# A change to a kernel

A Trainium2 kernel in Tile for eight cores. Each change is traced through the code before it is run; then its result is given, and at the end why.

## The inputs

From the reference program:

~~~python
kernel_name = 'mk_cond_seq_d4_seqx_r4_68aaa9'
~~~

The reference program's inputs, by name, type and shape, before any split over the cores:

~~~text
x: bfloat16 [16, 256, 256]
cond_256: bfloat16 [16, 64]
fside_BxS_0: bfloat16 [16, 256]
L0_cond_Wd: bfloat16 [128, 256]
L0_cond_bd: bfloat16 [128]
L0_cond_Wu: bfloat16 [256, 128]
L0_cond_bu: bfloat16 [256]
L0_cond_Wdd: bfloat16 [32768, 64]
L0_cond_bdd: bfloat16 [32768]
L0_cond_Wdu: bfloat16 [32768, 64]
L0_cond_bdu: bfloat16 [32768]
L1_cond_weight: bfloat16 [256]
L1_cond_bias: bfloat16 [256]
L1_cond_lin_w: bfloat16 [256, 64]
L1_cond_lin_b: bfloat16 [256]
L2_cond_W_t1: bfloat16 [256, 64]
L2_cond_b_t1: bfloat16 [256]
L2_cond_W_t2: bfloat16 [256, 256]
L2_cond_b_t2: bfloat16 [256]
L2_cond_W_c: bfloat16 [1536, 256]
L2_cond_b_c: bfloat16 [1536]
L2_cond_W_qkv: bfloat16 [768, 256]
L2_cond_b_qkv: bfloat16 [768]
L2_cond_W_o: bfloat16 [256, 256]
L2_cond_b_o: bfloat16 [256]
L2_cond_W_f1: bfloat16 [1024, 256]
L2_cond_b_f1: bfloat16 [1024]
L2_cond_W_f2: bfloat16 [256, 1024]
L2_cond_b_f2: bfloat16 [256]
L3_cond_norm_w: bfloat16 [256, 64]
L3_cond_up_w: bfloat16 [2048, 256]
L3_cond_down_w: bfloat16 [256, 1024]
~~~

## The kernel

This version passes the check below.

~~~python
from concourse import mybir
import concourse.bass as bass
from concourse.masks import make_identity
BF = mybir.dt.bfloat16
F32 = mybir.dt.float32
F16 = mybir.dt.float16
I32 = mybir.dt.int32
U16 = mybir.dt.uint16
AF = mybir.ActivationFunctionType
OP = mybir.AluOpType
AX = mybir.AxisListType
SH = ("core_a", "core_b", "hbm")
GROUPS = [list(range(8))]
SHIFT = 44.0
def input_shard_spec():
    return {
        "x": (SH, None, None),
        "L0_cond_Wdd": (SH, None),
        "L0_cond_Wdu": (SH, None),
    }
def _n(ap):
    n = 1
    for d in ap.shape[1:]:
        n *= d
    return n
def _esize(ap):
    return 4 if ap.dtype in (F32, I32) else 2
class Rec:
    HOP = 0.13
    def __init__(self, nc):
        self.nc = nc
        self.ops = []
        self.acc = {}
        self.free = {}
        self.now = 0.0
        self.direct = False
        self.cols = {}
        self.probe = None
        self.fill = None
        self.cls = None
        self.vector = _Eng(self, "vector")
        self.scalar = _Eng(self, "scalar")
        self.gpsimd = _Eng(self, "gpsimd")
        self.tensor = _Eng(self, "tensor")
    def _span(self, ap):
        row, sz = ap.ap[0][0], _esize(ap)
        if not isinstance(ap.offset, int):
            return ap.tensor.name, 0, 1 << 20
        lo = (ap.offset % row) if row else ap.offset
        hi = lo + sum(st * (n - 1) for st, n in ap.ap[1:]) + 1
        lo, hi = lo * sz, hi * sz
        if ap.tensor.name.startswith("ps_"):
            return ap.tensor.name, 0, 4096
        return ap.tensor.name, lo, hi
    def add(self, eng, dur, fn, reads, writes, after=()):
        if self.direct:
            return fn()
        if self.probe is not None:
            self.probe.append((eng, dur, fn))
            return 0
        i = len(self.ops)
        deps = {j for j in after if isinstance(j, int)}
        for ap, wr in [(a, False) for a in reads] + [(a, True) for a in writes]:
            name, lo, hi = self._span(ap)
            lst = self.acc.setdefault(name, [])
            keep = []
            for e in lst:
                l, h, j, w = e
                if l < hi and lo < h and (w or wr) and j != i:
                    deps.add(j)
                    if wr and lo <= l and h <= hi and j != i:
                        continue
                keep.append(e)
            keep.append((lo, hi, i, wr))
            self.acc[name] = keep
        self.ops.append(dict(e=eng, d=dur, fn=fn, deps=deps, end=None, done=False))
        if eng == "tensor":
            k = reads[0].shape[0]
            self.ops[i]["cols"] = (_n(writes[0]), 0.25 if k == 32 else k / 128.0)
            size = lambda n: 32 if n <= 32 else 64 if n <= 64 else 128
            self.ops[i]["cls"] = (size(k), size(writes[0].shape[0]))
            self.ops[i]["names"] = {a.tensor.name for a in writes}
        return i
    def pick(self, *calls):
        if self.direct:
            return calls[0]()
        i = calls[0]()
        o = self.ops[i]
        o["alt"] = [(o["e"], o["d"], o["fn"])]
        for c in calls[1:]:
            self.probe = []
            c()
            o["alt"].append(tuple(self.probe[0]))
            self.probe = None
        return i
    def arrive(self, ap, t):
        i = self.add("dma", 0.0, None, [], [ap])
        self.ops[i]["end"] = t
        self.ops[i]["done"] = True
    def _pe(self, t, cols, rows):
        w = int(t / 3.413)
        self.cols[w] = self.cols.get(w, 0) + cols * rows
        d = cols * (0.000513 if self.cols.get(w - 1, 0) >= 3060 else 0.000833)
        return max(0.027, d * (0.5 if rows < 0.5 else 1.0))
    def _enough(self, t):
        return self.cols.get(int(t / 3.413), 0) >= 3300
    def flush(self):
        ops = self.ops
        todo = [i for i, o in enumerate(ops) if not o["done"]]
        succ = {i: [] for i in todo}
        left = {}
        for i in todo:
            left[i] = 0
            for j in ops[i]["deps"]:
                if not ops[j]["done"]:
                    succ[j].append(i)
                    left[i] += 1
        prio = {}
        for i in reversed(todo):
            o = ops[i]
            prio[i] = o["d"] + max((prio[k] + (self.HOP if ops[k]["e"] != o["e"] else 0.03) for k in succ[i]), default=0.0)
        ready = [i for i in todo if left[i] == 0]
        while ready:
            best = None
            for i in ready:
                o = ops[i]
                if "rt" not in o:
                    o["rt"] = max((ops[j]["end"] + (self.HOP if ops[j]["e"] not in (o["e"], "dma") else 0.0) for j in o["deps"]), default=0.0)
                if "alt" in o:
                    o["e"], o["d"], o["fn"] = min(o["alt"], key=lambda a: max(o["rt"], self.free.get(a[0], 0.0)) + a[1])
                st = max(o["rt"], self.free.get(o["e"], 0.0) + (0.1 if o.get("cls") != self.cls and "cls" in o else 0.0))
                key = (round(st / 0.06), -prio[i], i)
                if best is None or key < best[0]:
                    best = (key, i, st)
            _, i, st = best
            o = ops[i]
            ready.remove(i)
            if o["e"] == "tensor":
                if self.fill is not None and self.fill[0].tensor.name in o["names"]:
                    self.fill = None
                while self.fill is not None and st - self.free["tensor"] > 0.35 and not self._enough(self.free["tensor"]):
                    self.fill[1]()
                    self.free["tensor"] += self._pe(self.free["tensor"], 512, 1.0)
                st = max(st, self.free["tensor"])
                self.cls = o["cls"]
                o["d"] = self._pe(st, *o["cols"])
            o["end"] = st + o["d"]
            o["done"] = True
            self.free[o["e"]] = o["end"]
            o["fn"]()
            for k in succ[i]:
                left[k] -= 1
                if left[k] == 0:
                    ready.append(k)
class _Eng:
    PE_COL = 0.00056
    def __init__(self, rec, name):
        self.rec, self.name = rec, name
    def __getattr__(self, op):
        def call(*args, after=(), **kw):
            real = getattr(getattr(self.rec.nc, self.name), op)
            isap = lambda a: type(a).__name__ == "AP"
            writes = [a for a in (args[0], kw.get("accum_out")) if isap(a)]
            reads = [a for a in args[1:] if isap(a)] + [v for k, v in kw.items() if isap(v) and k != "accum_out"]
            if op == "matmul" and not kw["start"]:
                pass
            return self.rec.add(self.name, self._dur(op, args, kw, writes, reads), lambda: real(*args, **kw), reads, writes, after)
        return call
    def _dur(self, op, args, kw, writes, reads):
        ps = any(a.tensor.name.startswith("ps_") for a in reads)
        big = [a for a in reads + writes if _n(a) > 1] or writes
        n = max(_n(a) for a in ([writes[0]] + reads[:1]))
        scal = sum(1 for a in reads[1:] if _n(a) == 1)
        if self.name == "tensor":
            k = reads[0].shape[0] if op == "matmul" else 128
            n = _n(writes[0])
            if op == "matmul" and k == 32:
                return max(0.027, n * self.PE_COL * 0.5)
            return max(0.027, n * self.PE_COL)
        if self.name == "scalar":
            return n / 1200.0 + (0.052 if ps else 0.094) + 0.094 * scal + (0.094 if "accum_out" in kw else 0)
        if self.name == "vector":
            two = all(_esize(a) == 2 for a in big)
            f = 1.0
            if not ps and op in ("tensor_scalar", "tensor_copy", "memset"):
                f = 4.0 if two else 2.0
            elif not ps and op == "tensor_tensor" and two:
                f = 2.0
            return max(0.066, n / f / 960.0 + 0.065 + 0.06 * scal)
        if op == "tensor_tensor":
            if args[3:4] == (mybir.AluOpType.pow,):
                return 0.664
            return max(0.1, n * 0.00245 if n < 1000 else n * 0.00196)
        return max(0.1, n * 0.00117)
def bc(ap, axis, n):
    shape = list(ap.shape)
    shape[axis] = n
    return ap.broadcast_to(shape)
def kernel(tc, ins, outs):
    nc = tc.nc
    out = outs[0]
    with tc.sbuf_pool(name="cst", bufs=1) as C, tc.sbuf_pool(name="alt", bufs=2) as W, tc.psum_pool(
        name="psp", bufs=1
    ) as PP:
        rec = Rec(nc)
        V, A, G, P = rec.vector, rec.scalar, rec.gpsimd, rec.tensor
        count = [0]
        def T(shape, dt=BF, name="t"):
            if rec.direct:
                n = 1
                for d in shape[1:]:
                    n *= d
                return W.tile(shape, dt, name=f"d_{n}_{dt}".replace(".", "_"), bufs=8 if n <= 8 else 2)
            count[0] += 1
            return C.tile(shape, dt, name=f"{name}_{count[0]}")
        big = [PP.tile([128, 2, 512], F32, name=f"ps_big{i}") for i in range(2)]
        acc = [PP.tile([128, 512], F32, name=f"ps_acc{i}") for i in range(2)]
        mmt = [PP.tile([128, 512], F32, name=f"ps_mm{i}") for i in range(2)]
        turn = [0]
        def mm(dt=F32):
            turn[0] += 1
            t = mmt[turn[0] % 2][:]
            return t if dt == F32 else t.bitcast(dt)
        def bank(i, dt=F32):
            t = big[i // 2][:, i % 2]
            return t if dt == F32 else t.bitcast(dt)
        order = tc.manual_schedule()
        order.__enter__()
        zer = T([128, 512])
        nc.vector.memset(zer[:], 0.0)
        ident = T([128, 128], name="ident")
        make_identity(nc, ident[:])
        for i in range(7):
            nc.tensor.matmul(big[1][:, i % 2], zer[:, 0:128], zer[:], start=True, stop=True)
        warm = T([1, 2], F32)
        nc.vector.memset(warm[:], 0.0)
        r1 = lambda ap: ap.rearrange("(o n) -> o n", o=1)
        def load(eng, t, ap, at):
            eng.dma_start(t, ap)
            rec.arrive(t, at)
        blk = [T([128, 4096], name="blk") for _ in range(2)]
        wddn = blk[0][:, 0:2048].rearrange("p (h j c) -> p h j c", h=2, j=8)
        wdun = blk[0][:, 2048:4096].rearrange("p (h j c) -> p h j c", h=2, j=8)
        tbuf = T([128, 2048], name="tbuf")
        condn = T([16, 64])
        w3 = T([128, 3, 2, 64])
        wt2 = T([128, 2, 256])
        col = lambda k: ins[k].rearrange("(t p) c -> p t c", p=128)
        load(nc.scalar, condn[:], ins["cond_256"][:, :], 3.6)
        load(nc.scalar, w3[:, 1], col("L2_cond_W_t1"), 4.8)
        load(nc.scalar, wt2[:], col("L2_cond_W_t2"), 6.0)
        nc.scalar.activation(warm[:, 1:2], warm[:, 0:1], AF.Tanh)
        pid_s = nc.scalar.partition_id()
        for t_, k, at in ((wddn, "L0_cond_Wdd", (3.8, 4.8)), (wdun, "L0_cond_Wdu", (5.7, 6.8))):
            v = ins[k].rearrange("(p h j two) c -> p h j (two c)", p=128, h=2, two=2)
            for h in range(2):
                load(nc.sync, t_[:, h], v[:, h], at[h])
        fsn = T([128, 256])
        nc.vector.memset(fsn[:], 0.0)
        wcn = T([128, 2, 256])
        nc.vector.memset(wcn[64:128, 1], 0.0)
        rowa = tbuf[0:1, :]
        nc.vector.memset(tbuf[:], 0.0)
        pid_g = nc.gpsimd.partition_id()
        load(nc.gpsimd, rowa[:, 0:256], r1(ins["L2_cond_b_t1"]), 5.6)
        load(nc.gpsimd, fsn[0:16, :], ins["fside_BxS_0"][:, :], 6.8)
        load(nc.gpsimd, rowa[:, 256:512], r1(ins["L2_cond_b_t2"]), 7.6)
        load(nc.gpsimd, wcn[:, 0], ins["L2_cond_W_c"][bass.ds(pid_g * 128, 128), :], 8.2)
        load(nc.gpsimd, wcn[0:64, 1], ins["L2_cond_W_c"][bass.ds(pid_g * 64 + 1024, 64), :], 8.6)
        load(nc.gpsimd, rowa[:, 512:2048], r1(ins["L2_cond_b_c"]), 9.0)
        xt = T([128, 2, 2, 256])
        load(nc.sync, xt[:], ins["x"].rearrange("b (p t) d -> p b t d", p=128), 7.6)
        wdn = T([128, 256])
        bddn = T([128, 256])
        wun = T([128, 2, 128])
        bdun = T([128, 2, 128])
        load(nc.sync, wdn[:], ins["L0_cond_Wd"][:, :], 7.8)
        load(nc.sync, bddn[:], ins["L0_cond_bdd"].rearrange("(n d) -> n d", n=128), 8.0)
        load(nc.sync, wun[:], ins["L0_cond_Wu"].rearrange("(t p) n -> p t n", p=128), 8.6)
        load(nc.sync, bdun[:], ins["L0_cond_bdu"].rearrange("(t p n) -> p t n", p=128, n=128), 9.1)
        load(nc.sync, w3[:, 0], col("L1_cond_lin_w"), 9.3)
        load(nc.sync, w3[:, 2], col("L3_cond_norm_w"), 9.5)
        vec = T([128, 128])
        rows = T([128, 256 * 4])
        nc.vector.memset(vec[:], 0.0)
        nc.vector.memset(rows[:], 0.0)
        lnw = T([128, 256])
        lnb = T([128, 256])
        ro = {}
        at = 0
        for k, n, when in (("L0_cond_bu", 256, 9.4), ("L1_cond_lin_b", 256, 9.5), ("L2_cond_b_o", 256, 11.1),
                           ("L2_cond_b_f2", 256, 11.6)):
            ro[k] = at
            load(nc.gpsimd, rows[0:1, at:at + n], r1(ins[k]), when)
            at += n
            if k == "L1_cond_lin_b":
                load(nc.gpsimd, vec[0:6, :], ins["L2_cond_b_qkv"].rearrange("(n p) -> n p", p=128), 9.5)
                load(nc.gpsimd, vec[6:7, :], r1(ins["L0_cond_bd"]), 9.6)
                load(nc.gpsimd, vec[7:15, :], ins["L2_cond_b_f1"].rearrange("(n p) -> n p", p=128), 10.0)
                load(nc.gpsimd, lnw[:], bc(r1(ins["L1_cond_weight"]), 0, 128), 10.2)
                load(nc.gpsimd, lnb[:], bc(r1(ins["L1_cond_bias"]), 0, 128), 10.8)
        def row(k, a=0, n=256):
            return rows[:, ro[k] + a:ro[k] + a + n]
        rec.free.update(scalar=3.6, vector=0.3, gpsimd=9.6, tensor=3.4)
        def const(shape, dt, v, name="k"):
            t = T(shape, dt, name)
            V.memset(t[:], v)
            return t
        ones = const([128, 128], BF, 0.0)
        V.memset(ones[0:1, :], 1.0)
        onesb = const([128, 128], BF, 1.0)
        onef = const([128, 1], F32, 1.0)
        c256 = const([128, 1], BF, 1.0 / 256.0)
        shift = const([128, 1], F32, -SHIFT)
        mhalf = const([128, 2], F32, -0.5)
        snd = T([128, 8, 68], F32, name="snd")
        rcv = T([128, 8, 68], F32, name="rcv")
        sv = snd[:].bitcast(BF)[:, :, 0:128].rearrange("p s (w b k) -> p w s b k", w=2, b=2)
        V.memset(snd[64:128, :, 66:68], 0.0)
        par = T([128, 2], F32)
        idv = ident[:].rearrange("p (w two i) -> p two w i", two=2, i=16)
        for i in range(2):
            V.tensor_reduce(par[:, i:i + 1], idv[:, i], axis=AX.XY, op=OP.add)
        V.tensor_scalar(par[:], par[:], 0.25, None, OP.mult)
        identh = T([128, 128], F16)
        V.tensor_copy(identh[:], ident[:])
        def tr(out_, in_, idt=None):
            k = in_.shape[0]
            P.transpose(out_, in_, (idt or ident)[0:k, 0:k])
        condT = T([128, 16])
        p = mm(BF)
        tr(p[0:64, 0:16], condn[:])
        tr(p[64:128, 0:16], condn[:])
        V.tensor_copy(condT[:], p[:, 0:16])
        condB = const([128, 2, 16], BF, 0.0)
        for t in range(2):
            V.tensor_copy(condB[64 * t:64 * t + 64, t], p[64 * t:64 * t + 64, 0:16])
        cT = T([128, 2, 2])
        A.activation(cT[:], condB[:, :, bass.ds(pid_s * 2, 2)], AF.Copy)
        wddT = blk[1][:, 0:2048].rearrange("p (n d j) -> p n d j", n=16, d=8)
        wduT = blk[1][:, 2048:4096].rearrange("p (n d j) -> p n d j", n=32, d=4)
        def hyperT(src, dst, vw, h, dve, b):
            p = b.bitcast(BF).rearrange("p (j c) -> p j c", j=8)
            for j in range(8):
                tr(p[:, j], src[:, h, j])
            o_ = dst.rearrange("p n d j -> p j n d")[:, h * 8:(h + 1) * 8]
            i_ = p.rearrange(vw, n=dst.shape[1])
            if dve:
                V.tensor_copy(o_, i_)
            else:
                A.activation(o_, i_, AF.Copy)
        def silu2(o, z):
            th = T([128, 32], F32)
            A.activation(th[:], z, AF.Tanh, scale=0.5)
            V.scalar_tensor_tensor(o, th[:], 1.0, z, OP.add, OP.mult)
        w3T = T([128, 3, 128])
        hyperT(wddn, wddT, "p j (n d) -> p j n d", 0, False, bank(0))
        p = mm(BF)
        tr(p[:, 0:128], w3[:, 1].rearrange("p t c -> p (t c)"))
        V.tensor_copy(w3T[:, 1], p[:, 0:128])
        hyperT(wddn, wddT, "p j (n d) -> p j n d", 1, True, bank(2))
        s1 = T([128, 2, 16])
        z = mm()
        P.matmul(z[:, 0:32], w3T[:, 1], condB[:].rearrange("p t b -> p (t b)"), start=True, stop=False)
        for t in range(2):
            P.matmul(z[:, t * 16:t * 16 + 16], tbuf[:, t * 128:(t + 1) * 128], ones[:, 0:16], start=False, stop=t == 1)
        silu2(s1[:].rearrange("p t b -> p (t b)"), z[:, 0:32])
        hyperT(wdun, wduT, "p j (n d) -> p j n d", 0, True, acc[0][:])
        wt2T = T([128, 2, 256])
        p = mm(BF)
        for t in range(2):
            for k in range(2):
                tr(p[:, k * 256 + t * 128:k * 256 + (t + 1) * 128], wt2[:, t, k * 128:(k + 1) * 128])
        V.tensor_scalar(wt2T[:].rearrange("p k d -> p (k d)"), p[:, 0:512], 0.5, None, OP.mult)
        s2 = T([128, 2, 16])
        z2 = mm()
        for t in range(2):
            c = slice(t * 16, t * 16 + 16)
            for k in range(2):
                P.matmul(z2[:, c], wt2T[:, k, t * 128:(t + 1) * 128], s1[:, k], start=k == 0, stop=False)
            P.matmul(z2[:, c], fsn[:, t * 128:(t + 1) * 128], ident[:, 0:16], start=False, stop=False)
            P.matmul(z2[:, c], tbuf[:, 256 + t * 128:256 + (t + 1) * 128], ones[:, 0:16], start=False, stop=True)
        silu2(s2[:].rearrange("p t b -> p (t b)"), z2[:, 0:32])
        hyperT(wdun, wduT, "p j (n d) -> p j n d", 1, False, acc[1][:])
        for n in range(16):
            for t in range(2):
                c0 = ((n % 2) * 8 + n // 2) * 16
                P.matmul(bank(2 * t)[:, c0:c0 + 16], wddT[64 * t:64 * t + 64, n].rearrange("p d j -> p (d j)"),
                         condT[64 * t:64 * t + 64, :], start=True, stop=True, tile_position=(64 * t, 0))
        for t in range(2):
            V.tensor_scalar(sv[:, 0, :, :, 16 * t:16 * t + 16], bank(2 * t)[:, 0:256].rearrange("p (k s b) -> p s b k", s=8, b=2),
                            0.1, None, OP.mult)
        hu = acc[0]
        for dd in range(32):
            for t in range(2):
                P.matmul(hu[64 * t:64 * t + 64, dd * 16:dd * 16 + 16], wduT[64 * t:64 * t + 64, dd].rearrange("p d j -> p (d j)"),
                         condT[64 * t:64 * t + 64, :], start=True, stop=True, tile_position=(64 * t, 64 * t))
        A.activation(sv[:, 1], hu[:].rearrange("p (k s b) -> p s b k", s=8, b=2), AF.Copy, scale=0.1)
        wcT = T([128, 2, 256])
        p = mm(BF)
        for k in range(2):
            tr(p[:, k * 256:k * 256 + 128], wcn[:, 0, k * 128:(k + 1) * 128])
            tr(p[:, k * 256 + 128:k * 256 + 256], wcn[:, 1, k * 128:(k + 1) * 128])
        V.tensor_scalar(wcT[:].rearrange("p k d -> p (k d)"), p[:, 0:512], 0.5, None, OP.mult)
        bcc = const([128, 256], BF, 0.0)
        A.activation(bcc[:, 0:128], tbuf[:, bass.ds(pid_s * 128 + 512, 128)], AF.Copy)
        A.activation(bcc[:, 128:192], tbuf[:, bass.ds(pid_s * 64 + 1536, 64)], AF.Copy)
        z = mm()
        for i in range(2):
            for k in range(2):
                P.matmul(z[:, i * 16:i * 16 + 16], wcT[:, k, i * 128:i * 128 + 128], s2[:, k], start=k == 0, stop=False)
            P.matmul(z[:, i * 16:i * 16 + 16], bcc[:, i * 128:i * 128 + 128], ones[:, 0:16], start=False, stop=True)
        V.tensor_copy(snd[:, :, 64:66], z[:, 0:16].rearrange("p (s b) -> p s b", b=2))
        V.tensor_copy(snd[0:64, :, 66:68], z[0:64, 16:32].rearrange("p (s b) -> p s b", b=2))
        xT = T([128, 2, 2, 2, 128])
        for b in range(2):
            p = (acc[1][:] if b == 0 else bank(2)).bitcast(BF)[:, 0:512].rearrange("p (t u c) -> p t u c", t=2, u=2)
            for tt in range(2):
                for t in range(2):
                    tr(p[:, t, tt], xt[:, b, tt, t::2])
            if b == 0:
                V.tensor_copy(xT[:, :, b], p)
            else:
                A.activation(xT[:, :, b], p, AF.Copy)
        bsd = T([128, 256])
        V.scalar_tensor_tensor(bsd[:], bddn[:], 0.1, wdn[:], OP.mult, OP.add)
        bsu = T([128, 2, 128])
        for t in range(2):
            V.scalar_tensor_tensor(bsu[:, t].rearrange("p (u n) -> p n u", u=2), bdun[:, t].rearrange("p (n u) -> p n u", u=2),
                                   0.1, wun[:, t].rearrange("p (n u) -> p n u", u=2), OP.mult, OP.add)
        bsdT = T([128, 2, 128])
        bsuT = T([128, 256])
        p = bank(0, BF)
        for t in range(2):
            tr(p[:, t * 128:(t + 1) * 128], bsd[:, t::2])
            tr(p[:, 256 + t * 128:256 + (t + 1) * 128], bsu[:, t])
        V.tensor_copy(bsdT[:].rearrange("p t (u n) -> p t n u", u=2), p[:, 0:256].rearrange("p (t n u) -> p t n u", t=2, u=2))
        A.activation(bsuT[:], p[:, 256:512], AF.Copy)
        vecs = T([128, 128])
        G.tensor_copy(vecs[:].rearrange("p (t i) -> p i t", t=2), vec[:].rearrange("p (i t) -> p i t", t=2))
        p = mm(BF)
        tr(p[:, 0:128], vec[:])
        tr(p[:, 128:256], vecs[:])
        vT = T([128, 15], F32)
        V.tensor_copy(vT[:], p[:, 0:15])
        bvT = T([128, 2])
        V.tensor_copy(bvT[:], p[:, 4:6])
        bdT = T([128, 1], F32)
        V.tensor_copy(bdT[:], p[:, 134:135])
        bq1 = T([128, 2], F32)
        V.tensor_scalar(bq1[:], vT[:, 0:2], par[:, 1:2], None, OP.mult)
        p = mm(BF)
        for i, c in ((0, 0), (1, 2)):
            tr(p[:, i * 128:(i + 1) * 128], w3[:, c].rearrange("p t c -> p (t c)"))
        A.activation(w3T[:, 0::2], p[:, 0:256].rearrange("p (i d) -> p i d", i=2), AF.Copy)
        p = mm()
        for b in range(2):
            for t in range(2):
                P.matmul(p[:, b * 256 + t * 128:b * 256 + (t + 1) * 128], bc(cT[:, t, b:b + 1], 1, 128), w3T[:, 0], start=b + t == 0, stop=False)
        P.matmul(p, ones[:], bc(row("L1_cond_lin_b").unsqueeze(1), 1, 2), start=False, stop=True)
        tb = T([128, 2, 256])
        A.activation(tb[:].rearrange("p b d -> p (b d)"), p, AF.Tanh)
        sc3 = T([128, 2, 2], F32)
        p = mm()
        P.matmul(p[:, 0:4], w3T[:, 2], cT[:].rearrange("p t b -> p (t b)"), start=True, stop=True)
        V.tensor_scalar(sc3[:].rearrange("p t b -> p (t b)"), p[:, 0:4], 1.0, None, OP.add)
        w2 = T([128, 256])
        V.tensor_tensor(w2[:], lnw[:], lnw[:], OP.mult)
        rec.flush()
        sent = max(rec.ops[i]["end"] for lo, hi, i, w in rec.acc[snd.name if hasattr(snd, "name") else snd[:].tensor.name] if w)
        with tc.collective(replica_groups=GROUPS, shared_outs=[rcv[:]], sems=1) as cc:
            (s,) = cc.sems
            cc.remote_dma_broadcast_einops(rcv[:], snd[:], remote_sem=s, rearrange="R p S f -> S p R f")
            cc.wait_inc(s, 16, acquire=[rcv[:]])
        rv = rcv[:].bitcast(BF)[:, :, 0:128].rearrange("p r (w b k) -> p w b r k", w=2, b=2)
        got = sent + 2.2
        rec.arrive(rcv[:], got)
        rec.free["gpsimd"] = sent + 0.3
        rec.fill = (big[1][:], lambda: nc.tensor.matmul(big[1][:, 1], zer[:, 0:128], zer[:], start=True, stop=True))
        def gcol(c, b):
            return rcv[:, c, 64 + b:65 + b]
        def wT(key, at):
            o_, i_ = ins[key].shape
            t = T([128, i_ // 128, o_], name="wT")
            nc.sync.dma_start_transpose(t[:], ins[key][:, :])
            rec.arrive(t[:], got + at)
            return t
        wqkvT = wT("L2_cond_W_qkv", 4.1)
        woT = wT("L2_cond_W_o", 4.9)
        wf1T = wT("L2_cond_W_f1", 7.4)
        wf2T = wT("L2_cond_W_f2", 9.4)
        wdT = wT("L3_cond_down_w", 11.5)
        wupT = wT("L3_cond_up_w", 15.4)
        lb2 = T([128, 256], F32)
        G.tensor_tensor(lb2[:], lnw[:], lnb[:], OP.mult)
        G.tensor_tensor(lb2[:], lb2[:], lnb[:], OP.add)
        cc1 = T([128, 2, 256])
        for b in range(2):
            tb2 = T([128, 256], F32)
            G.tensor_tensor(tb2[:], tb[:, b], lnw[:], OP.mult)
            G.tensor_tensor(cc1[:, b], tb2[:], lb2[:], OP.add)
        va = T([128, 2, 2, 16, 17])
        G.memset(va[:, 0], 1.0)
        G.memset(va[:, 1], 1.0)
        def rstd(var, n, eps, scale=None):
            v = T([128, n], F32)
            r = T([128, n], F32)
            if scale is None:
                V.tensor_scalar(v[:], var, eps, None, OP.add)
            else:
                V.tensor_scalar(v[:], var, scale, eps, OP.mult, OP.add)
            G.tensor_tensor(r[:], v[:], mhalf[:, 0:n], OP.pow)
            return r
        def stats(mv, src):
            st = T([128, 6], F32)
            V.bn_stats(st[:], src)
            V.bn_aggr(mv, st[:])
        wdb = T([128, 2, 2, 128])
        y = T([128, 2, 2, 256])
        hT = T([128, 2, 2, 2, 128])
        qm = T([128, 2, 2, 2, 256])
        kT = T([128, 2, 2, 256])
        def normT(src, mv, rs, g, dst, b, split):
            n = T([128, 2, 256])
            q = mm(BF)[:, 0:512].rearrange("p (k t c) -> p k t c", k=2, t=2)
            for tt in range(2):
                V.tensor_scalar(n[:, tt], src[:, tt], mv[:, tt, 0:1], rs[tt][:], OP.subtract, OP.mult)
                for k in range(2):
                    tr(q[:, k, tt], n[:, tt, k * 128:(k + 1) * 128])
            for k in range(2):
                i_ = q[:, k].rearrange("p t c -> p (t c)")
                if k == 0 or not split:
                    V.tensor_scalar(dst[:, k], i_, gcol(g + k, b), gcol(g + 2 + k, b), OP.mult, OP.add)
                else:
                    A.activation(dst[:, k], i_, AF.Identity, bias=gcol(g + 2 + k, b), scale=gcol(g + k, b))
            return n
        def lift(b):
            for t in range(2):
                V.tensor_tensor(wdb[:, b, t].rearrange("p (u r n) -> p u r n", u=2, r=8),
                                rv[:, 0, b, :, t * 16:(t + 1) * 16].rearrange("p r (u n) -> p u r n", u=2),
                                bsdT[:, t].rearrange("p (u r n) -> p u r n", u=2, r=8), OP.add)
            dn = mm()[:, 0:256]
            for t in range(2):
                P.matmul(dn, wdb[:, b, t], xT[:, t, b], start=t == 0, stop=t == 1)
            dnr = T([128, 256])
            A.activation(dnr[:], dn, AF.Relu, bias=bdT[:])
            x0 = acc[b][:].rearrange("p (t d) -> p t d", t=2)
            mv = T([128, 2, 2], F32)
            t1 = T([128, 2, 256], F32)
            P.matmul(x0, ident[:], xt[:, b], start=True, stop=False)
            P.matmul(x0, ones[:], bc(row("L0_cond_bu").unsqueeze(1), 1, 2), start=False, stop=False)
            for tt in range(2):
                P.matmul(x0[:, tt], dnr[:, tt * 128:(tt + 1) * 128], bsuT[:], start=False, stop=False)
                P.matmul(x0[:, tt], dnr[:, tt * 128:(tt + 1) * 128], rv[:, 1, b], start=False, stop=tt == 1)
            for tt in range(2):
                stats(mv[:, tt], x0[:, tt])
            r = rstd(mv[:, :, 1], 2, 1e-5)
            mv2 = T([128, 2, 2], F32)
            for tt in range(2):
                V.scalar_tensor_tensor(t1[:, tt], x0[:, tt], mv[:, tt, 0:1], w2[:], OP.subtract, OP.mult)
            rs = []
            for tt in range(2):
                V.scalar_tensor_tensor(y[:, b, tt], t1[:, tt], r[:, tt:tt + 1], cc1[:, b], OP.mult, OP.add)
                stats(mv2[:, tt], y[:, b, tt])
                rs.append(rstd(mv2[:, tt, 1:2], 1, 1e-5))
            return mv2, rs
        def qkv(b, mv2, rs):
            n = normT(y[:, b], mv2, rs, 0, hT[:, :, b].rearrange("p k t c -> p k (t c)"), b, b == 0)
            p = mm()
            for k in range(2):
                for tt in range(2):
                    P.matmul(p[:, k:k + 1], n[:, tt, k * 128:(k + 1) * 128], c256[:], start=tt == 0, stop=tt == 1)
            hb = T([128, 2])
            for k in range(2):
                A.activation(hb[:, k:k + 1], p[:, k:k + 1], AF.Identity, bias=gcol(k + 2, b), scale=gcol(k, b))
            for j in range(2):
                for k in range(2):
                    P.matmul(p[:, 2 + j:3 + j], wqkvT[:, k, 256 + j * 128:384 + j * 128], hb[:, k:k + 1], start=k == 0, stop=k == 1)
            kb = T([128, 2], F32)
            V.tensor_scalar(kb[:], p[:, 2:4], -1.0, None, OP.mult)
            h = lambda k: hT[:, k, b].rearrange("p t c -> p (t c)")
            for j in (0, 2, 1, 3):
                q = mm()[:, 0:256]
                for k in range(2):
                    P.matmul(q, wqkvT[:, k, j * 128:(j + 1) * 128], h(k), start=k == 0, stop=k == 1)
                if j < 2:
                    V.tensor_scalar(qm[:, b, 0, j], q, vT[:, j:j + 1], par[:, 0:1], OP.add, OP.mult)
                    if b == 0:
                        A.activation(qm[:, b, 1, j], q, AF.Identity, bias=bq1[:, j:j + 1], scale=par[:, 1:2])
                    else:
                        V.tensor_scalar(qm[:, b, 1, j], q, vT[:, j:j + 1], par[:, 1:2], OP.add, OP.mult)
                elif b == 0:
                    A.activation(kT[:, b, j - 2], q, AF.Identity, bias=kb[:, j - 2:j - 1])
                else:
                    V.tensor_scalar(kT[:, b, j - 2], q, kb[:, j - 2:j - 1], None, OP.add)
            q = mm().rearrange("p (t d) -> p t d", t=2)
            for tt in range(2):
                for k in range(2):
                    P.matmul(q[:, tt], hT[:, k, b, tt], wqkvT[:, k, 512:768], start=k == 0, stop=k == 1)
            for tt in range(2):
                V.tensor_copy(va[:, b, tt, :, 0:16], q[:, tt].rearrange("p (h e) -> p h e", e=16))
        o_n = T([128, 2, 2, 256])
        rd = T([128, 2, 2, 2, 8, 1], F32)
        es = [T([128, 2, 2, 2, 128], name="e") for _ in range(5)]
        chunk = [0]
        lastexp = [0]
        nmT = T([128, 2, 128], name="nmT")
        nm = T([128, 128], name="nm")
        def negmax(b):
            for qt in range(2):
                V.memset(nm[:], 0.0)
                for half in range(2):
                    for wp in range(2):
                        s_ = big[wp]
                        for i in range(2):
                            for w2_ in range(2):
                                w = wp * 2 + w2_
                                P.matmul(s_[:, w2_, i * 256:(i + 1) * 256], qm[32 * w:32 * w + 32, b, i, half, qt * 128:(qt + 1) * 128],
                                         kT[32 * w:32 * w + 32, b, half], start=True, stop=True, tile_position=(32 * w, 0))
                        V.tensor_reduce(nm[:].rearrange("q (w j) -> q w j", j=32)[:, wp * 2:wp * 2 + 2, half * 2:half * 2 + 2],
                                        s_[:].rearrange("p a (c k) -> p a c k", c=2), axis=AX.X, op=OP.max, negate=True)
                q = mm(BF)[:, 0:128]
                tr(q, nm[:])
                V.tensor_copy(nmT[:, qt], q)
        def attend(b, safe=False):
            for half in range(2):
                o = acc[b][:, 0:272].rearrange("p (t h e) -> p t h e", t=2, h=8)
                for wp in range(2):
                    for i in range(2):
                        s_ = big[chunk[0] % 2]
                        e = es[chunk[0] % 5]
                        chunk[0] += 1
                        for kt in range(2):
                            for w2_ in range(2):
                                w = wp * 2 + w2_
                                dst = s_[:, w2_, kt * 256:(kt + 1) * 256]
                                P.matmul(dst, kT[32 * w:32 * w + 32, b, half, kt * 128:(kt + 1) * 128], qm[32 * w:32 * w + 32, b, i, half],
                                         start=True, stop=not safe, tile_position=(32 * w, 0))
                                if safe:
                                    c0 = 32 * w + half * 2 + i
                                    P.matmul(dst, bc(ident[32 * w:32 * w + 32, c0:c0 + 1], 1, 128),
                                             nmT[32 * w:32 * w + 32].rearrange("p a c -> p (a c)"),
                                             start=False, stop=True, tile_position=(32 * w, 0))
                        lastexp[0] = A.activation(e[:].rearrange("p a b c d -> p (a b c d)"), s_[:].rearrange("p a b -> p (a b)"), AF.Exp,
                                                  bias=0.0 if safe else shift[:])
                        for w2_ in range(2):
                            hh = (wp * 2 + w2_) * 2 + i
                            for qt in range(2):
                                for kt in range(2):
                                    P.matmul(o[:, qt, hh], e[:, w2_, kt, qt], va[:, b, kt, half * 8 + hh], start=kt == 0, stop=kt == 1)
                V.reciprocal(rd[:, b, half], o[:, :, :, 16:17])
                V.tensor_tensor(o_n[:, b, :, half * 128:(half + 1) * 128].rearrange("p t (h e) -> p t h e", e=16), o[:, :, :, 0:16],
                                bc(rd[:, b, half], 3, 16), OP.mult)
        wo = T([128, 2, 2, 256])
        wf2 = T([128, 2, 8, 256])
        rb = T([128, 2, 2, 256])
        abc = T([128, 2, 2, 256])
        def either(o_, a_, b_, op):
            rec.pick(lambda: V.tensor_tensor(o_, a_, b_, op), lambda: G.tensor_tensor(o_, a_, b_, op))
        def gates():
            ab = T([128, 8, 2])
            V.tensor_copy(ab[:], rcv[:, :, 66:68])
            for b in range(2):
                p = bank(2 * b)
                for R in range(8):
                    P.matmul(p[:, R * 64:(R + 1) * 64], bc(ab[:, R, b:b + 1], 1, 128), ident[:, 0:64], start=True, stop=True)
                (V.tensor_copy if b else lambda o_, i_: A.activation(o_, i_, AF.Copy))(abc[:, b].rearrange("p a d -> p (a d)"), p)
            p = bank(0)[0:1, 0:256]
            for k in range(2):
                P.matmul(p, bvT[:, k:k + 1], woT[:, k], start=k == 0, stop=k == 1)
            bo = T([128, 256], F32)
            G.memset(rb[:], 0.0)
            V.tensor_tensor(bo[0:1], p, row("L2_cond_b_o")[0:1], OP.add)
            for b in range(2):
                for k in range(2):
                    either(wo[:, b, k], woT[:, k], abc[:, b, 0], OP.mult)
                either(rb[0:1, b, 0], bo[0:1], abc[0:1, b, 0], OP.mult)
                either(rb[0:1, b, 1], row("L2_cond_b_f2")[0:1], abc[0:1, b, 1], OP.mult)
            for b in range(2):
                for k in range(8):
                    either(wf2[:, b, k], wf2T[:, k], abc[:, b, 1], OP.mult)
        tern = T([128, 8, 256], F16)
        mw = T([128, 1], F32)
        def ternary():
            wab = tbuf[:].rearrange("p (k d) -> p k d", k=8)
            V.tensor_scalar(wab.bitcast(U16), wdT[:].bitcast(U16), 0x7FFF, None, OP.bitwise_and)
            p = mm()[:, 0:256]
            for k in range(8):
                P.matmul(p, onesb[:], wab[:, k], start=k == 0, stop=k == 7)
            V.tensor_reduce(mw[:], p, axis=AX.X, op=OP.add)
            V.tensor_scalar(mw[:], mw[:], 1.0 / 262144.0, 1e-5, OP.mult, OP.max)
            iw = T([128, 1], F32)
            V.reciprocal(iw[:], mw[:])
            tn = tbuf[:].bitcast(F16).rearrange("p (k d) -> p k d", k=8)
            V.tensor_scalar(tern[:], wdT[:], iw[:], 0.5, OP.mult, OP.is_gt)
            V.tensor_scalar(tn, wdT[:], iw[:], -0.5, OP.mult, OP.is_lt)
            for k in range(8):
                either(tern[:, k], tern[:, k], tn[:, k], OP.subtract)
        x2 = T([128, 2, 2, 256])
        x3 = T([128, 2, 2, 256])
        ms = T([128, 2, 2], F32)
        yo = T([128, 2, 512])
        h2T = T([128, 2, 2, 256])
        gs = blk[0][:].rearrange("p (b j k t) -> p b j k t", b=2, j=2, k=4)
        hhs = blk[1][:].bitcast(F32).rearrange("p (t j f) -> p t j f", t=2, j=2)
        sqj = T([128, 256])
        ggs = [T([128, 512]) for _ in range(3)]
        qis = [T([128, 1024], F16) for _ in range(2)]
        qTs = [T([128, 8, 128], F16) for _ in range(2)]
        turns = [0]
        lastg = [0]
        def proj(b):
            q = mm(BF)[:, 0:512].rearrange("p (k t c) -> p k t c", k=2, t=2)
            for tt in range(2):
                for k in range(2):
                    tr(q[:, k, tt], o_n[:, b, tt, k * 128:(k + 1) * 128])
            oT = T([128, 2, 2, 128])
            V.tensor_copy(oT[:], q)
            p = acc[b][:].rearrange("p (t d) -> p t d", t=2)
            mv = T([128, 2, 2], F32)
            for tt in range(2):
                P.matmul(p[:, tt], ones[:], rb[:, b, 0], start=True, stop=False)
                for k in range(2):
                    P.matmul(p[:, tt], oT[:, k, tt], wo[:, b, k], start=False, stop=k == 1)
            rs = []
            for tt in range(2):
                V.tensor_tensor(x2[:, b, tt], p[:, tt], y[:, b, tt], OP.add)
                stats(mv[:, tt], x2[:, b, tt])
                rs.append(rstd(mv[:, tt, 1:2], 1, 1e-5))
            normT(x2[:, b], mv, rs, 4, h2T[:, b], b, b == 1)
        def ffn(b):
            for jj in range(4):
                f1 = big[jj % 2]
                for i in range(2):
                    c = (jj * 2 + i) * 128
                    for k in range(2):
                        P.matmul(f1[:, i, 0:256], wf1T[:, k, c:c + 128], h2T[:, b, k], start=k == 0, stop=k == 1)
                for i in range(2):
                    j = jj * 2 + i
                    lastg[0] = A.activation(gs[:, b, j // 4, j % 4], f1[:, i, 0:256], AF.Gelu_apprx_tanh, bias=vT[:, 7 + j:8 + j], after=lastexp)
            p = acc[b][:].rearrange("p (t d) -> p t d", t=2)
            for tt in range(2):
                P.matmul(p[:, tt], ones[:], rb[:, b, 1], start=True, stop=False)
                for k in range(8):
                    P.matmul(p[:, tt], gs[:, b, k // 4, k % 4, tt * 128:(tt + 1) * 128], wf2[:, b, k], start=False, stop=k == 7)
            for tt in range(2):
                V.tensor_tensor(x3[:, b, tt], p[:, tt], x2[:, b, tt], OP.add)
                A.activation(sqj[:], x3[:, b, tt], AF.Square, accum_out=ms[:, b, tt:tt + 1])
        def glu(b):
            r3 = rstd(ms[:, b], 2, 1e-6, 1.0 / 256.0)
            q = mm(BF)[:, 0:512].rearrange("p (k t c) -> p k t c", k=2, t=2)
            uT = T([128, 2, 2, 128])
            for tt in range(2):
                for k in range(2):
                    tr(q[:, k, tt], x3[:, b, tt, k * 128:(k + 1) * 128])
            for k in range(2):
                V.tensor_scalar(uT[:, k], q[:, k], sc3[:, k, b:b + 1], None, OP.mult)
            for tt in range(2):
                hh = hhs[:, tt]
                for j in range(2):
                    u = big[j]
                    for gv in (1, 0):
                        for k in range(2):
                            c0 = gv * 1024 + j * 512
                            P.matmul(u[:, gv], uT[:, k, tt], wupT[:, k, c0:c0 + 512], start=k == 0, stop=k == 1)
                    gg = ggs[turns[0] % 3]
                    turns[0] += 1
                    A.activation(gg[:], u[:, 1], AF.Gelu, scale=r3[:, tt:tt + 1], after=lastg)
                    V.scalar_tensor_tensor(hh[:, j], u[:, 0], r3[:, tt:tt + 1], gg[:], OP.mult, OP.mult)
                am = T([128, 1], F32)
                hf = hh.rearrange("p a b -> p (a b)")
                V.tensor_reduce(am[:], hf, axis=AX.X, op=OP.max, apply_absolute_value=True)
                V.tensor_scalar(am[:], am[:], 1e-5, 1.0 / 127.0, OP.max, OP.mult)
                sq = T([128, 1], F32)
                V.reciprocal(sq[:], am[:])
                co = T([128, 1], F32)
                V.tensor_tensor(co[:], am[:], mw[:], OP.mult)
                qi = qis[tt]
                rec.pick(lambda: V.tensor_scalar(qi[:], hf, sq[:], 1536.0, OP.mult, OP.add),
                         lambda: A.activation(qi[:], hf, AF.Copy, scale=sq[:], bias=1536.0))
                q = mm(F16).rearrange("p (k c) -> p k c", k=8)
                for k in range(8):
                    tr(q[:, k], qi[:, k * 128:(k + 1) * 128], identh)
                qT = qTs[tt]
                A.activation(qT[:].rearrange("p k c -> p (k c)"), q.rearrange("p k c -> p (k c)"), AF.Copy, bias=-1536.0)
                yp = acc[tt][:, 0:256]
                for k in range(8):
                    P.matmul(yp, qT[:, k], tern[:, k], start=k == 0, stop=k == 7)
                V.scalar_tensor_tensor(yo[:, b, tt * 256:(tt + 1) * 256], yp, co[:], x3[:, b, tt], OP.mult, OP.add)
                send(b, tt)
        fi = T([1, 1], I32)
        cnts = T([128, 8, 1], F32)
        def gather(dst, src, then=None):
            def go():
                with tc.collective(replica_groups=GROUPS, shared_outs=[dst], sems=1) as cc:
                    (s,) = cc.sems
                    cc.remote_dma_broadcast_einops(dst, src, remote_sem=s, repeat="R p f -> S p R f")
                    cc.wait_inc(s, 16, acquire=[dst])
                if then is not None:
                    then()
            rec.add("link", 1.6, go, [src], [dst])
        def flag():
            f = T([128, 2, 64], F32)
            cnt = T([128, 1], F32)
            rdf = rd[:].rearrange("p a b c d e -> p (a b c d e)")
            V.tensor_scalar(f[:, 0], rdf, 1e-30, None, OP.is_gt)
            V.scalar_tensor_tensor(f[:, 1], rdf, 1e30, f[:, 0], OP.is_lt, OP.mult, accum_out=cnt[:])
            gather(cnts[:], cnt[:])
        def verdict():
            p = mm()[0:1, 0:8]
            P.matmul(p, onef[:], cnts[:, :, 0], start=True, stop=True)
            most = T([1, 1], F32)
            V.tensor_reduce(most[:], p, axis=AX.X, op=OP.min)
            V.tensor_scalar(fi[:], most[:], 8192.0, None, OP.not_equal)
        ov = out.rearrange("(r b) (p t) d -> b t p r d", p=128, b=2)
        evs = [[T([128, 8, 256], name="ev") for _ in range(2)] for _ in range(2)]
        def send(b, tt):
            gather(evs[b][tt][:], yo[:, b, tt * 256:(tt + 1) * 256], lambda: nc.sync.dma_start(ov[b, tt], evs[b][tt][:]))
        up = [lift(b) for b in range(2)]
        gates()
        for b in range(2):
            qkv(b, *up[b])
        attend(0)
        attend(1)
        flag()
        proj(0)
        ternary()
        proj(1)
        ffn(0)
        ffn(1)
        glu(0)
        verdict()
        glu(1)
        rec.flush()
        order.__exit__(None, None, None)
        fl = nc.values_load(fi[0:1, 0:1], min_val=0, max_val=1)
        rec.direct = True
        with tc.If(fl != 0, preferred_fallthrough_block=False):
            for b in range(2):
                negmax(b)
                attend(b, True)
                proj(b)
                ffn(b)
            for b in range(2):
                glu(b)
~~~

## The check

Each version is built for the chip and then run in the instruction-level simulator with its race detector on. The run must end, and the outputs must be finite and agree with the reference within bounds. A version can fail by a data race, a semaphore race, a deadlock, NaN or inf, wrong values, a read of memory that it has not written, or a refusal by the build. The simulator fills memory that was never written with NaN and refuses most reads of bytes that still belong to an earlier tile. Tile gives a tile its slot at its first write; tiles of one tag take their slots in the order in which the code first writes them, while other ready work may be reordered; a deadlock over slots is found when the kernel is built.

## Change 1, to the kernel above

~~~diff
--- before.py
+++ after.py
@@ -11,7 +11,7 @@
 AX = mybir.AxisListType
 SH = ("core_a", "core_b", "hbm")
 GROUPS = [list(range(8))]
-SHIFT = 44.0
+SHIFT = 140.0
 def input_shard_spec():
     return {
         "x": (SH, None, None),
@@ -811,7 +811,7 @@
             P.matmul(p, onef[:], cnts[:, :, 0], start=True, stop=True)
             most = T([1, 1], F32)
             V.tensor_reduce(most[:], p, axis=AX.X, op=OP.min)
-            V.tensor_scalar(fi[:], most[:], 8192.0, None, OP.not_equal)
+            V.tensor_scalar(fi[:], most[:], 8192.0, None, OP.is_equal)
         ov = out.rearrange("(r b) (p t) d -> b t p r d", p=128, b=2)
         evs = [[T([128, 8, 256], name="ev") for _ in range(2)] for _ in range(2)]
         def send(b, tt):
~~~

### Trace

1. Hunk 1 alters `SHIFT = 44.0` to `140.0`. The constant reaches `shift = const([128, 1], F32, -SHIFT)`, a [128,1] F32 SBUF tile used as the Exp bias in `attend`. Hunk 2 alters the operator writing `fi` in `verdict` from `OP.not_equal` to `OP.is_equal`, same immediate 8192.0; `fi` is [1,1] I32 and is read by `nc.values_load`. No bank, tag, semaphore or shape moves.

2. Legality. `V.memset(t[:], -140.0)` writes the same 512 bytes as before, and its reader takes `bias=0.0 if safe else shift[:]`. `OP.is_equal` is a comparison like the `is_gt`, `is_lt` and `not_equal` already in the kernel, on a [1,1] operand, giving 0 or 1, inside `min_val=0, max_val=1`. Both closed.

3. Ordering. Does the recorder schedule differently? `_dur` uses operand sizes and the op name `tensor_scalar`, not the ALU code or the memset value, so durations and dependencies are identical. `rcv`, `cnts` and `evs` keep their collectives and `wait_inc(s, 16, ...)`. No new race arises before the branch.

4. The count. `rd` is [128,2,2,2,8,1]: 64 values per partition. `f[:, 0]` is 1 where rd > 1e-30; `f[:, 1]` multiplies that by rd < 1e30 and `accum_out=cnt` sums it. A healthy partition gives 64. `gather(cnts[:], cnt[:])` brings 8 columns; `P.matmul(p, onef[:], cnts[:, :, 0])` sums 128 partitions: 128 × 64 = 8192 per core. `OP.min` over 8 columns gives 8192 only if every row on every core is healthy.

5. Meaning of the branch. Earlier: fi = 1 when the minimum differs from 8192, so the block with `negmax` and `attend(b, True)` ran for unhealthy rows. Now fi = 1 when all 8192 are healthy on every core, and 0 when any is not. All cores hold the same eight counts, so would they disagree over entering the block with its collectives? They take the same side, so no hang from divergence. If everything is healthy, the safe path merely recomputes a sound answer, so the inversion alone would cost time in that case.

6. What is healthy now? The denominator is the seventeenth column of `va`, ones, so it is the sum over 256 keys of exp(s − SHIFT). rd < 1e30 needs a sum above 1e-30, about exp(−69). With 44, a row maximum above roughly −25 suffices; with 140, it must exceed roughly 71 (about 66 if all 256 keys tie). The upper side moves from about 113 to about 209.

7. Are row maxima that large? `qm` carries `par`, built from `par * 0.25`, that is 1/sqrt(16). Keys have their average subtracted by `kb` (`V.tensor_scalar(kb[:], p[:, 2:4], -1.0, ...)`, using `c256` = 1/256), so a row's scores average about zero over its 256 keys and its maximum is at or above about zero. Rows per core: 2 batches × 16 heads × 256 queries = 8192, over eight cores 65536. The input scales are not printed; yet for all rows to survive, each maximum must be tens above its mean. The smallest of 65536 maxima lying above about 50 is improbable.

8. A low row by hand: maximum 10. Every exponent is at most −130; exp(−130) is about 3e-57, below the smallest fp32 subnormal (about 1e-45), and bf16 has the same exponent range. All 256 entries of `e` are 0. Both matmuls give 0; `V.reciprocal(rd[:, b, half], ...)` gives inf; `o * rd` is 0 × inf = NaN in `o_n`. A row of maximum 60 still gives exp(−80), about 2e-35, usable though flagged.

9. Is the NaN replaced? The inf fails rd < 1e30, the count drops below 8192, fi = 0, and the safe block is skipped. `proj` carries the NaN through `oT` into `x2`, `ffn` into `x3`, and `glu` adds `x3` in the final `scalar_tensor_tensor` to `yo`. Even if a max in the quantiser dropped NaN, this addition keeps it. `send` already stores it to `out`.

10. Weighing. The two edits reinforce each other: the shift makes low rows underflow, and the inverted verdict skips exactly the recomputation meant for them. Only uniformly enormous scores would rescue it. No ordering or legality fault precedes this, so the forecast is inf in `rd` and NaN in the output.

Verdict before the run: it produces NaN or inf (chance of passing: 5 in 100).

### Result

The version produced NaN or inf.

~~~text
concourse.bass_interp.WorkerFailure: Worker process crashed during simulation: 1 (exit code 1), 2 (exit code 1), 3 (exit code 1), 4 (exit code 1), 5 (exit code 1), 6 (exit code 1), 7 (exit code 1), 8 (exit code 1)
Worker 1 raised bass_rust.NonfiniteError: t_72_475 has 32752 nonfinite elements, 99.951171875%
(The other workers' errors are in this exception's `raised`, and on stderr.)
~~~

## Why change 1 failed

Another version passed the same check. Against the failing version:

~~~diff
--- before.py
+++ after.py
@@ -11,7 +11,7 @@
 AX = mybir.AxisListType
 SH = ("core_a", "core_b", "hbm")
 GROUPS = [list(range(8))]
-SHIFT = 140.0
+SHIFT = 44.0
 def input_shard_spec():
     return {
         "x": (SH, None, None),
~~~

The rule is arithmetic in the code: exp(s − SHIFT) must leave every softmax denominator nonzero. With `SHIFT = 140.0` the Exp in `attend` gives zeros in bf16 `e` unless a score reaches about 48. The ones column of `va` then sums to 0, and `V.reciprocal(rd[:, b, half], o[:, :, :, 16:17])` gives inf.

The figures fit. Counting `T()` calls makes `rd` the 72nd tile, so `t_72_475` is likely `rd`. `V.tensor_tensor` reads it as `bc(rd[:, b, half], 3, 16)`: 128 × 2 × 8 × 16 = 32768 elements. The 32752 nonfinite are 2047 of 2048 denominators, each repeated 16 times. Likely the first such read stops the simulator, before `flag` or `verdict` matter.

`SHIFT = 44.0` is the whole repair and cures it: the denominators stay above zero. The same reciprocal stood in the starting kernel, protected by that 44.

On a chip this version would be harmed too (not run): the zero denominators leave attention undefined, the count falls short of 8192, `OP.is_equal` sets `fi` to 0, and the `negmax` / `attend(b, True)` recomputation is skipped, so the bad rows reach `out`. Under the old `OP.not_equal` the block would have recomputed them.

The trace in hindsight. Step 8 decided it: the zeros in `e` and the zero sum lead to the inf in `rd`, which is what the message counts. The result settles step 7's estimate, which rested on input scales not printed: 2047 of the 2048 denominators read had underflowed.

The inverted verdict of steps 5, 9 and 10 was not needed for this failure; it decides only what would follow on a chip. The passing version still has `OP.is_equal`. As step 5 foresaw, healthy counts there send it into the safe block, which recomputes a sound answer.

To carry over. When a constant subtracted inside a softmax exponent changes, compute the row maximum at which every exponent underflows in the stored dtype and the reciprocal of the sum becomes inf. If a fallback is meant to catch such rows, check the sense of its test in the same pass.
